# A change to a kernel

A Trainium2 kernel in raw Bass. Each change is traced through the code before it is run; then its result is given, and at the end why.

## The inputs

The reference program's inputs, by name, type and shape:

~~~text
x: float32 [8, 64, 512]
ctx_1024: float32 [8, 1601, 512]
mask_SxS2_ik0: int32 [64, 1601]
L0_xattn_Wq: float32 [512, 512]
L0_xattn_Wk: float32 [512, 512]
L0_xattn_Wv: float32 [512, 512]
L0_xattn_gru_wih: float32 [1536, 512]
L0_xattn_gru_whh: float32 [1536, 512]
L0_xattn_gru_bih: float32 [1536]
L0_xattn_gru_bhh: float32 [1536]
L0_xattn_slot_norm_w: float32 [512]
L0_xattn_input_norm_w: float32 [512]
L0_attn_ln_w: float32 [512]
L0_attn_ln_b: float32 [512]
L0_attn_A_log: float32 [512, 16]
L0_attn_B_mat: float32 [512, 16]
L0_attn_C_mat: float32 [512, 16]
L0_attn_D_vec: float32 [512]
L0_attn_out_w: float32 [512, 512]
L0_attn_out_b: float32 [512]
L0_attn_ln2_w: float32 [512]
L0_attn_ln2_b: float32 [512]
L0_attn_ffn1_w: float32 [2048, 512]
L0_attn_ffn1_b: float32 [2048]
L0_attn_ffn2_w: float32 [512, 2048]
L0_attn_ffn2_b: float32 [512]
L0_ffn_conv_w: float32 [512, 512, 3]
L0_ffn_conv_b: float32 [512]
L0_ffn_wqkv: float32 [1536, 512]
L0_ffn_bqkv: float32 [1536]
L0_ffn_wo: float32 [512, 512]
L0_ffn_bo: float32 [512]
L0_ffn_ln1_g: float32 [512]
L0_ffn_ln1_b: float32 [512]
L0_ffn_gate_w: float32 [512, 8]
L0_ffn_gate_b: float32 [8]
L0_ffn_w1: float32 [8, 512, 2048]
L0_ffn_b1: float32 [8, 2048]
L0_ffn_w2: float32 [8, 2048, 512]
L0_ffn_b2: float32 [8, 512]
L0_ffn_ln2_g: float32 [512]
L0_ffn_ln2_b: float32 [512]
L1_xattn_Wq: float32 [512, 512]
L1_xattn_bq: float32 [512]
L1_xattn_Wk: float32 [512, 512]
L1_xattn_bk: float32 [512]
L1_xattn_Wv: float32 [512, 512]
L1_xattn_bv: float32 [512]
L1_xattn_Wo: float32 [512, 512]
L1_xattn_bo: float32 [512]
L1_attn_Wq: float32 [512, 512]
L1_attn_bq: float32 [512]
L1_attn_Wk: float32 [512, 512]
L1_attn_bk: float32 [512]
L1_attn_Wv: float32 [512, 512]
L1_attn_bv: float32 [512]
L1_attn_Wo: float32 [512, 512]
L1_attn_bo: float32 [512]
L1_ffn_router_w: float32 [512, 8]
L1_ffn_w1: float32 [8, 512, 2048]
L1_ffn_w2: float32 [8, 2048, 512]
~~~

## The kernel

This version passes the check below. Parts that the changes do not touch are left out, as marked.

~~~python
import numpy as np
import concourse.bass as bass
from concourse import mybir
from contextlib import ExitStack, contextmanager
FP32, BF16, I32 = mybir.dt.float32, mybir.dt.bfloat16, mybir.dt.int32
FP32R = mybir.dt.float32r
ALU, ACT, AX = mybir.AluOpType, mybir.ActivationFunctionType, mybir.AxisListType
B, S, D = 8, 64, 512
T = B * S
P = 128
KC = D // P
M = 1601
MT = -(-M // P)
MP = MT * P
MLAST = M - (MT - 1) * P
HALF = [(0, 6), (6, MT - 6)]
H, HD = 16, 32
# ... lines 18 to 20 left out
CAP = T // E_
N_STATE = 16
RING = 4
MB = MP // 4
NEG = -1e30
AHEAD = 100
S1_TILES = ["wq", "wk", "wv"] + [f"{w}{g}" for g in (0, 2, 1) for w in ("whh", "wih")]
SMALL = [f"s1.{n}" for n in S1_TILES]
SMALL += ["s2.out"] + [f"s2.{w}{j}" for j in range(FS) for w in ("ffn1_", "ffn2_")]
SMALL += [f"s3.conv{k}" for k in range(3)] + ["s3.wq", "s3.wk", "s3.wv", "s3.wo"]
SMALL += ["s4.wq", "s4.wk", "s4.wv", "s4.wo", "s5.wq", "s5.wk", "s5.wv", "s5.wo"]
AT = {n: i for i, n in enumerate(SMALL)}
# ... lines 33 to 39 stand in the diff
    _n += _w
NVEC = _n
ROWS = [("gate_b", 8), ("bv3", D), ("bv4", D), ("bv5", D), ("iota_slot", D), ("iota_e", 4 * E_), ("in_last", 1)]
RAT, _n = {}, 0
for _k, _w in ROWS:
    RAT[_k] = _n
    _n += _w
NROW = _n
# ... lines 48 to 50 left out
        self.at, self.per = {}, {}
# ... lines 52 to 60 left out
    def step(self, name=None, by=1):
        return self.load(self.own_key, name, by)
    def same(self, name, other=None):
        self.new.at[name] = self.new.at[other] if other else (self.own_key, self.count[self.own_key], self.inside)
    def done(self, name, back=0):
        key, n, loop = self.marks.at.get(name, (self.own_key, 1, None))
        per, reps = self.marks.per.get((loop, key), (0, 1))
        if loop is None:
            return self.sems[key], n
        if loop == self.inside:
            assert n - per * back >= 0, (name, n, per)
            return self.sems[key], n - per * back + self.i * per
        return self.sems[key], n + per * (reps - 1)
# ... lines 74 to 81 left out
        self.new.at[name] = (key, self.count[key], loop)
    def own(self):
        n = self.count.get(self.own_key, 0)
        if self.inside is not None:
            n = n + self.i * self.marks.per.get((self.inside, self.own_key), (0, 1))[0]
        return self.sems[self.own_key], n
    @contextmanager
    def loop(self, eng, name, reps):
        before = dict(self.count)
# ... lines 91 to 104 left out
def build(nc, marks, new, t, stages=(1, 2, 3, 4, 5, 6)):
    ctx = ExitStack()
    with ctx:
        address = {}
        def sb(name, shape, dt=FP32):
            address[name] = nc.sbuf_base
            return ctx.enter_context(nc.sbuf_tensor(name, shape, dt))
        def part(name, of, k=0, n=D):
            return nc.alloc_sbuf_tensor_at(name, [P, KC, n], FP32R, offset=address[of] + round(4 * k * KC * D))
        X = sb("X", [P, KC, T])
        TS = [sb(f"T{k}", [P, KC, T]) for k in range(6)]
        ring = [sb(f"ring{s}", [P, KC, D]) for s in range(RING)]
        RA, RB, RC = (sb(n, [P, MT * D]) for n in ("RA", "RB", "RC"))
        n0 = HALF[0][1]
# ... lines 119 to 129 left out
        rows = sb("rows", [P, NROW])
# ... lines 131 to 135 left out
        rstd = sb("rstd", [P, T])
# ... lines 137 to 141 left out
        maskneg = sb("maskneg", [P, MP], BF16)
# ... lines 143 to 148 left out
        CL = [part("C_low0", "RA", 0, n0 * P), part("C_low1", "RA", n0 * P / D, HALF[1][1] * P)]
        CH = [part("C_high0", "T4", 0, n0 * P), part("C_high1", "T0", 0, HALF[1][1] * P)]
# ... lines 151 to 160 left out
        PS = ctx.enter_context(nc.psum_tensor("PS", [P, 8, 512], FP32))
        def v(name, c=0):
            k = VAT[name] + c
            return vec[:, k:k + 1]
        def row(name, n):
            return rows[:, RAT[name]:RAT[name] + n]
        sems = {n: ctx.enter_context(nc.semaphore(n)) for n in sem_names()}
        block = ctx.enter_context(nc.Block())
        def bank(k, n=512):
            return PS[:, k, 0:n]
# ... lines 171 to 189 left out
        slot, before, place = {}, {}, 0
        last = [None] * RING
        for name, tile in order:
            if tile is None:
                place = -(-place // RING) * RING
# ... lines 195 to 230 left out
        def linear_pe(pe, at, tag, terms, banks, outs, after=(), chunks=None):
# ... lines 232 to 275 left out
        def by_group(a):
# ... lines 277 to 283 left out
        def norm_mean(pe, at, tag, x, after, k0=0):
# ... lines 285 to 294 left out
        def norm_scale(pe, at, tag, k0=0):
# ... lines 296 to 301 left out
        def norm_root(act, at, tag, eps):
            act.wait_ge(*at.done(f"{tag}.var"))
            act.activation(RSTD, PS[:, 6, P:2 * P], ACT.Sqrt, bias=v(eps)).then_inc(*at.step(f"{tag}.root"))
        def norm_act(act, at, tag, eps, xc):
            act.activation(unread[:, :], C["ident"][:, 0:1], ACT.Sqrt).then_inc(*at.step())
            for c in range(KC):
                act.wait_ge(*at.done(f"{tag}.centred.{c}"))
                act.activation(TS[5][:, c, :], xc[:, c, :], ACT.Square).then_inc(*at.step(f"{tag}.square.{c}"))
            norm_root(act, at, tag, eps)
        def norm_centre(dve, at, tag, x, xc, k0=0):
# ... lines 312 to 314 left out
            for c in range(KC):
                dve.tensor_tensor(by_group(xc[:, c, :]), by_group(x[:, c, :]), spread(k0), ALU.subtract).then_inc(*at.step(f"{tag}.centred.{c}"))
# ... lines 317 to 319 left out
        def norm_apply(dve, at, tag, xc, y, w=None, b=None, k0=0):
            dve.wait_ge(*at.done(f"{tag}.scale"))
# ... lines 322 to 332 left out
        def norm_dve(dve, at, tag, x, y, w=None, b=None, xc=None, k0=0):
# ... lines 334 to 367 left out
        def s1_pool(pool, at):
# ... lines 369 to 392 left out
            pool.wait_ge(*at.done("s1.wk"))
# ... lines 394 to 399 left out
            for it in range(3):
                L, N = f"s1.{it}", f"s1.{it + 1}"
# ... lines 402 to 441 left out
        def s1_pe(pe, at):
# ... lines 443 to 458 left out
            def product(oc):
                if oc == 0:
                    pe.wait_ge(*at.done("s1.wq"))
                    pe.wait_ge(*at.done("s1.wk"))
# ... lines 463 to 478 left out
            for it in range(3):
# ... lines 480 to 496 left out
                def transposes(b, h):
# ... lines 498 to 507 left out
                    mm.then_inc(*at.step(f"{L}.T{h}.{b}"))
# ... lines 509 to 530 left out
                def turn(b):
# ... lines 532 to 554 left out
                def recurrent(k, between=None):
                    w, tag, banks, first, last = GRU[k]
                    xh, xl, ready = (SLH, SLL, "state") if w[:3] == "whh" else (SNH, SNL, "update")
                    pe.wait_ge(*at.done(f"{L}.{w}.low"))
                    for oc in range(KC):
# ... lines 560 to 565 left out
                        for c in range(KC):
                            if oc == 0 and tag == "r":
                                pe.wait_ge(*at.done(f"{L}.{ready}.low{c}"))
# ... lines 569 to 618 left out
        def s1_act(act, at):
            def product_out(oc):
                act.wait_ge(*at.done(f"s1.G.{oc}"))
                act.activation(wt("s1.0.G")[:, oc, :], bank(PBANK[oc]), ACT.Copy, scale=v("slot_w", oc)).then_inc(*at.step(f"s1.G.{oc}.out"))
            def merged_out(j, kcs):
                g = GATES[j]
                for kc in kcs:
# ... lines 626 to 630 left out
                    act.activation(SPARE[j][kc], bank(MBANK[j][kc]).rearrange("p (c k) -> p c k", c=KC), ACT.Copy,
                                   scale=v("in_w", kc)).then_inc(*at.step(f"s1.m{g}.{kc}.out"))
# ... lines 633 to 635 left out
            def q_out(L, oc):
                act.wait_ge(*at.done(f"{L}.q.{oc}"))
                act.activation(SN[:, oc, :], bank(oc), ACT.Copy, scale=inws[:, oc:oc + 1]).then_inc(*at.step(f"{L}.q.{oc}.out"))
            def squares(b, h):
# ... lines 640 to 643 left out
                for m in range(m0, m0 + mt):
                    act.activation(unused[m % 2], cn(0, m), ACT.Square, accum_out=ssq[:, 0, m:m + 1]).then_inc(*at.step(f"s1.0.ssq.{b}"))
# ... lines 646 to 659 left out
            for it in range(3):
# ... lines 661 to 672 left out
                act.activation(rstd[:, :], bank(6), ACT.Sqrt, bias=v("eps6")).then_inc(*at.step(f"{L}.rms.root"))
                for oc in (1, 2, 3):
                    q_out(L, oc)
                def scores_out(b, h):
                    m0, mt = HALF[h]
                    act.wait_ge(*at.done(f"{L}.S{h}.{b}"))
                    if b:
                        act.wait_ge(*at.done(f"{L}.T{h}.{b - 1}"))
# ... lines 681 to 697 left out
                def high(k):
# ... lines 699 to 786 left out
            dve.tensor_tensor(kconv[:, :, 0:1], kconv[:, :, 0:1], vec[:, VAT["D"]:VAT["D"] + 4].unsqueeze(2), ALU.add).then_inc(*at.step("s2.response"))
            dve.wait_ge(*at.own())
        def s1_dve(dve, at):
# ... lines 790 to 794 left out
            def squares(b, h):
# ... lines 796 to 799 left out
                for m in range(m0, m0 + mt):
                    dve.wait_ge(*at.own())
                    dve.scalar_tensor_tensor(out=unused[2], in0=cn(1, m), scalar=1.0, in1=cn(1, m), op0=ALU.mult, op1=ALU.mult,
                                             accum_out=ssq[:, 1, m:m + 1]).then_inc(*at.step())
# ... lines 804 to 817 left out
            for it in range(3):
# ... lines 819 to 883 left out
                def low(k):
                    w = f"{L}.{GRU[k][0]}"
                    dve.wait_ge(*at.done(w + ".high"))
                    dve.tensor_tensor(ring_part[slot[w]][:, :, :], wt(w)[:, :, :], GH[k % 2][:, :, :].bitcast(FP32),
                                      ALU.subtract).then_inc(*at.step(w + ".low"))
# ... lines 889 to 897 left out
                for b in range(PAIRS):
# ... lines 899 to 911 left out
                    if b == PAIRS - 2:
                        if it == 0:
                            dve.wait_ge(*at.done(f"s1.m{GATES[1]}.stored"))
                        for c in range(KC):
                            dve.wait_ge(*at.done(f"{L}.state.high{c}"))
                            dve.tensor_tensor(SLL[:, c, :], SL[:, c, :], SLH[:, c, :].bitcast(FP32), ALU.subtract).then_inc(*at.step(f"{L}.state.low{c}"))
# ... lines 918 to 929 left out
                for c in range(KC):
                    dve.wait_ge(*at.done(f"{L}.update.high{c}"))
                    dve.tensor_tensor(SNL[:, c, :], UP[:, c, :], SNH[:, c, :].bitcast(FP32), ALU.subtract).then_inc(*at.step(f"{L}.update.low{c}"))
# ... lines 933 to 965 left out
        def expert_pe(pe, at, tag, w, ahead=None, between=None, turned={}):
            def hidden(s, k):
                pe.wait_ge(*at.done(w(k) + ".low"))
                for oc in range(KC):
# ... lines 970 to 973 left out
                    if (s, oc) in turned:
                        pe.wait_ge(*at.done(turned[s, oc]))
# ... lines 976 to 979 left out
            def output(s, k):
                pe.wait_ge(*at.done(w(k) + ".low"))
                for oc in range(KC):
                    if s == 0 and bank_reader.get(4 + oc):
                        pe.wait_ge(*at.done(bank_reader[4 + oc]))
                    for c in range(KC):
                        if oc == 0:
                            pe.wait_ge(*at.done(f"{tag}.h{s}.{c}.low"))
# ... lines 988 to 1002 left out
        def expert_high(act, at, w, k, ahead=None):
# ... lines 1004 to 1008 left out
            act.activation(high_at(k)[:, :, :], wt(w(k))[:, :, :], ACT.Copy).then_inc(*at.step(w(k) + ".high"))
        def expert_low(eng, at, w, k):
            eng.wait_ge(*at.done(w(k) + ".high"))
            eng.tensor_tensor(ring_part[slot[w(k)]][:, :, :], wt(w(k))[:, :, :], high_at(k)[:, :, :].bitcast(FP32),
                              ALU.subtract).then_inc(*at.step(w(k) + ".low"))
        def expert_act(act, at, tag, w, func, bias, raw, made, ahead=None, w_ahead=None, between=None):
            for k, x in enumerate(EXPERT):
# ... lines 1016 to 1028 left out
                for oc in range(KC):
                    act.wait_ge(*at.done(f"{tag}.h{s}.{oc}"))
                    if s:
                        act.wait_ge(*at.done(f"{tag}.h{s - 1}.{oc}.low"))
                    elif ahead:
                        act.wait_ge(*at.done(f"{ahead}.h3.{oc}.low"))
                    act.activation(raw[:, oc, :], bank(oc), func, bias=bias(4 * s + oc)).then_inc(*at.step())
                    act.activation(HH[s % 2][:, oc, :], bank(oc), func, bias=bias(4 * s + oc)).then_inc(*at.step(f"{tag}.h{s}.{oc}.out"))
                if between and k in between:
                    between[k]()
        def expert_dve(dve, at, tag, w, raw, made, between=None):
            for k, x in enumerate(EXPERT):
                if k + 1 < len(EXPERT) and k + 1 >= made:
                    expert_low(dve, at, w, k + 1)
                if x[0] == "a":
                    s = int(x[1])
                    for oc in range(KC):
                        dve.wait_ge(*at.done(f"{tag}.h{s}.{oc}.out"))
                        dve.tensor_tensor(HL[s % 2][:, oc, :], raw[:, oc, :], HH[s % 2][:, oc, :].bitcast(FP32),
                                          ALU.subtract).then_inc(*at.step(f"{tag}.h{s}.{oc}.low"))
                if between and k in between:
                    between[k]()
        def split_act(act, at, tag, x, ready, b):
            for c in range(KC):
                act.wait_ge(*at.done(f"{ready}.{c}"))
                act.activation(XH[:, c, :], x[:, c, :], ACT.Identity, bias=v(b, c)).then_inc(*at.step(f"{tag}.high{c}"))
        def split_dve(dve, at, tag, x, b):
            for c in range(KC):
                dve.wait_ge(*at.done(f"{tag}.high{c}"))
# ... lines 1058 to 1097 left out
        def s2_act(act, at):
# ... lines 1099 to 1102 left out
            act.activation(RSTD2, RSTD2, ACT.Sqrt, bias=v("eps5")).then_inc(*at.step("s2.ln1.root"))
            diagonals_act(act, at, range(EARLY, len(lag_groups)))
            for c in CONV_PE:
                act.wait_ge(*at.done(f"s2.lags.{c}.{S // LAGS - 1}"))
                n = pe_from[c] * S
                act.activation(Y2[:, c, n:T], bank(c)[:, n:T], ACT.Silu).then_inc(*at.step())
# ... lines 1109 to 1181 left out
        def values_of(pe, at, tag, V, bp):
            for g in range(KC):
# ... lines 1184 to 1190 left out
                mm.then_inc(*at.step(f"{tag}.T{bp}.{g}"))
# ... lines 1192 to 1194 left out
            for g in range(KC):
                pe.wait_ge(*at.done(f"{tag}.T{bp}.{g}.out"))
# ... lines 1197 to 1202 left out
        def attn_act(act, at, tag):
            def exps(bp):
                act.wait_ge(*at.done(f"{tag}.sub{bp}"))
                act.activation(raw5[bp % 2], raw5[bp % 2], ACT.Exp, scale=HD ** -0.5).then_inc(*at.step(f"{tag}.exp{bp}"))
            exps(0)
            exps(1)
            for bp in range(NBP):
                for g in range(KC):
                    act.wait_ge(*at.done(f"{tag}.T{bp}.{g}"))
                    if bp:
                        act.wait_ge(*at.done(f"{tag}.O{bp - 1}"))
                    act.activation(PT[:, g, :], bank(4 + g % 3), ACT.Copy).then_inc(*at.step(f"{tag}.T{bp}.{g}.out"))
                if bp + 2 < NBP:
                    exps(bp + 2)
        def attn_dve(dve, at, tag, O, mask, values):
            def maxima(bp):
                x, m = raw5[bp % 2], peak[bp % 2]
                ps = PS[:, 0:G, 0:KC * S].rearrange("p a (g k) -> p a g k", k=S)
                dve.wait_ge(*at.done(f"{tag}.S{bp}"))
                if bp >= 2:
                    dve.wait_ge(*at.done(f"{tag}.p{bp - 2}"))
                if mask:
                    dve.tensor_tensor(x.rearrange("p (a g) k -> p a (g k)", a=G), PS[:, 0:G, 0:KC * S],
                                      causal.rearrange("p g k -> p (g k)").unsqueeze(1).broadcast_to([P, G, KC * S]), ALU.add).then_inc(*at.step(f"{tag}.raw{bp}"))
                    dve.wait_ge(*at.own())
                    dve.tensor_reduce(m, x, AX.X, ALU.max).then_inc(*at.step())
                    dve.wait_ge(*at.own())
                    dve.tensor_tensor(x, x, m.unsqueeze(2).broadcast_to([P, H, S]), ALU.subtract).then_inc(*at.step(f"{tag}.sub{bp}"))
                    return
                dve.tensor_reduce(m.rearrange("p (a g) -> p a g", a=G), ps, AX.X, ALU.max).then_inc(*at.step())
                dve.wait_ge(*at.own())
                dve.tensor_tensor(x.rearrange("p (a g) k -> p a g k", a=G), ps,
                                  m.rearrange("p (a g) -> p a g", a=G).unsqueeze(3).broadcast_to([P, G, KC, S]), ALU.subtract).then_inc(*at.step(f"{tag}.sub{bp}"))
                at.same(f"{tag}.raw{bp}", f"{tag}.sub{bp}")
            def normalise(bp):
# ... lines 1238 to 1243 left out
                if bp >= 2:
                    dve.wait_ge(*at.done(f"{tag}.T{bp - 2}.3"))
# ... lines 1246 to 1264 left out
        def values_pe(pe, at, tag, w, x, banks, tts=range(T // P)):
# ... lines 1266 to 1277 left out
        def values_dve(dve, at, tag, V, bias, banks, tts=range(T // P)):
            for tt in tts:
                dve.wait_ge(*at.done(f"{tag}.{tt}"))
                dve.tensor_tensor(V[:, tt, :], bank(banks[tt % len(banks)]), row(bias, D), ALU.add).then_inc(*at.step(f"{tag}.{tt}.out"))
# ... lines 1282 to 1316 left out
        def gate_dve(dve, at, tag, bias, k):
            bc = lambda a: a.unsqueeze(2).broadcast_to([P, 4, E_])
            dve.wait_ge(*at.done(f"{tag}.logits"))
            dve.tensor_tensor(ga, gate_logits(k), row(bias, E_).unsqueeze(1).broadcast_to([P, 4, E_]), ALU.add).then_inc(*at.step(f"{tag}.logits.out"))
# ... lines 1321 to 1330 left out
        def high_part(act, at, w, high):
            act.wait_ge(*at.done(w))
            act.activation(high[:, :, :], wt(w)[:, :, :], ACT.Copy).then_inc(*at.step(w + ".high"))
        def low_part(eng, at, w, high):
            eng.wait_ge(*at.done(w + ".high"))
            eng.tensor_tensor(ring_part[slot[w]][:, :, :], wt(w)[:, :, :], high[:, :, :].bitcast(FP32), ALU.subtract).then_inc(*at.step(w + ".low"))
        def inner(xp, c):
            return xp[:, c, :, 1:S + 1]
        def linear3_pe(pe, at, tag, w, banks):
            pe.wait_ge(*at.done(w + ".low"))
            for oc in range(KC):
                if bank_reader.get(banks[oc]):
                    pe.wait_ge(*at.done(bank_reader[banks[oc]]))
                for c in range(KC):
                    if oc == 0:
                        pe.wait_ge(*at.done(f"s3.x3.low{c}"))
# ... lines 1347 to 1350 left out
        def s3_pool(pool, at):
# ... lines 1352 to 1366 left out
            pool.dma_start(PB, gates_out.unsqueeze(0).broadcast_to([P, E_, T])).then_inc(*at.load("gates_spread", "s3.pb"))
            for i in range(1, E_):
                expert_low(pool, at, MOE(i), 0)
        def s3_pe(pe, at):
# ... lines 1371 to 1384 left out
            pe.wait_ge(*at.done("s3.conv0.low"))
            for c in range(KC):
                pe.wait_ge(*at.done(f"s3.xp.low{c}"))
# ... lines 1388 to 1390 left out
            for k in (1, 2):
                pe.wait_ge(*at.done(f"s3.conv{k}.low"))
# ... lines 1393 to 1426 left out
        def s3_act(act, at):
# ... lines 1428 to 1430 left out
            for c in range(KC):
                act.wait_ge(*at.done(f"s3.ln.done.{c}"))
                act.activation(inner(XPH, c), TS[0][:, c, :].rearrange("p (b s) -> p b s", b=B), ACT.Copy).then_inc(*at.step(f"s3.xp.high{c}"))
            high_part(act, at, "s3.wq", W3H["s3.wq"])
            high_part(act, at, "s3.wk", W3H["s3.wk"])
            for c in range(KC):
                act.wait_ge(*at.done(f"s3.cv.{c}"))
                act.activation(X3[:, c, :], bank(c), ACT.Identity, bias=v("conv_b", c)).then_inc(*at.step())
                act.activation(X3H[:, c, :], bank(c), ACT.Identity, bias=v("conv_b", c)).then_inc(*at.step(f"s3.cv.{c}.out"))
# ... lines 1440 to 1454 left out
        def s3_dve(dve, at):
            def padded_low(c):
                dve.wait_ge(*at.done(f"s3.xp.high{c}"))
                dve.tensor_tensor(inner(XPL, c), TS[0][:, c, :].rearrange("p (b s) -> p b s", b=B), inner(XPH, c).bitcast(FP32),
                                  ALU.subtract).then_inc(*at.step(f"s3.xp.low{c}"))
            norm_centre(dve, at, "s3.ln", X, TS[0])
            norm_inverse(dve, at, "s3.ln")
            dve.wait_ge(*at.done("s3.ln.scale"))
            for c in range(KC):
                dve.tensor_tensor(by_group(TS[0][:, c, :]), by_group(TS[0][:, c, :]), spread(4), ALU.mult).then_inc(*at.step(f"s3.ln.done.{c}"))
# ... lines 1465 to 1468 left out
            for c in range(KC):
                dve.wait_ge(*at.done(f"s3.cv.{c}.out"))
                dve.tensor_tensor(X3L[:, c, :], X3[:, c, :], X3H[:, c, :].bitcast(FP32), ALU.subtract).then_inc(*at.step(f"s3.x3.low{c}"))
# ... lines 1472 to 1484 left out
            for i in range(E_):
# ... lines 1486 to 1489 left out
                for c in range(KC):
                    dve.wait_ge(*at.done(f"{L}.y{c}"))
                    to = tmp if i else acc
# ... lines 1493 to 1505 left out
            for c in range(KC):
                dve.tensor_tensor(X[:, c, :], X[:, c, :], acc[:, c, :], ALU.add).then_inc(*at.step(f"x3.{c}"))
            at.same("x3")
        KT = RC[:, 0:KC * MP].rearrange("p (g m) -> p g m", g=KC)
# ... lines 1510 to 1515 stand in the diff
        turned = [PTs[:, 0:4, :], PTs[:, 4:8, :],
                  TS[5][:, 2, :].rearrange("p (m q) -> p m q", q=P), TS[5][:, 3, :].rearrange("p (m q) -> p m q", q=P)]
        least4 = [[misc[:, 4 + 4 * a + 2 * q:6 + 4 * a + 2 * q] for q in (0, 1)] for a in (0, 1)]
        total4 = [[misc[:, 12 + 2 * a + q:13 + 2 * a + q] for q in (0, 1)] for a in (0, 1)]
        TG = [(k, min(4, MT - k)) for k in range(0, MT, 4)]
        NG = len(TG)
        BLOCKS = KC * NG * 2
        TBANK = [4, 5, 7]
        BY_DVE = [5, 7]
        SCALE = HD ** -0.5
        W4 = {}
        if 4 in stages:
# ... lines 1528 to 1533 stand in the diff
            pool.memset(KT[:, :, n0 * P + M1:MP], 0.0).then_inc(*at.step("s4.pad"))
            for b in range(B):
                N, L = f"s4.{b}", f"s4.{b - 1}"
                m0, mt = HALF[0]
# ... lines 1538 to 1543 left out
                pool.tensor_copy(CH[0][:, :, :], CT[0][:, :, :]).then_inc(*at.step(f"{N}.high0"))
                pool.wait_ge(*at.own())
                pool.tensor_tensor(CL[0][:, :, :], CT[0][:, :, :], CH[0][:, :, :].bitcast(FP32), ALU.subtract).then_inc(*at.step(f"{N}.low0"))
                m0, mt = HALF[1]
                if b:
                    pool.wait_ge(*at.done(f"{L}.t{BLOCKS - 1}"))
                pool.dma_start(CT[1][:, :, :], t["ctxT"][b, :, :, m0 * P:(m0 + mt) * P]).then_inc(*at.load("ctxT_loaded01", f"{N}.ct1"))
        def s4_pe(pe, at):
            norm_pe(pe, at, "s4.ln", X, chunk_steps("x3.") if 3 in stages else ["x"])
            linear_pe(pe, at, "s4.q", [("s4.wq", N4)], (0, 1, 2, 3), range(KC), chunks="s4.ln.done")
# ... lines 1554 to 1559 stand in the diff
                for oc in range(KC):
                    for j in (0, 1):
                        n = 2 * oc + j
                        m = slice(*KCOLS[h][j])
                        w = m.stop - m.start
                        if n >= 4:
                            pe.wait_ge(*at.done(f"{N}.K{h}.{n - 4}.out"))
                        elif h:
                            pe.wait_ge(*at.done(f"{N}.K0.{n + 4}.out"))
# ... lines 1569 to 1578 stand in the diff
                m0, mt = HALF[h]
                for j in js:
                    if j >= 2:
                        pe.wait_ge(*at.done(f"{N}.V{h}.{j - 2}.out"))
                    elif h:
                        pe.wait_ge(*at.done(f"{N}.V0.{HALF[0][1] - 2 + j}.out"))
                    elif b:
                        pe.wait_ge(*at.done(f"s4.{b - 1}.t{BLOCKS - 2 + j}.out"))
                    for c in range(KC):
                        k, m = 4 + (m0 + j) % 2, slice(j * P, (j + 1) * P)
                        pe.matmul(bank(k), CH[h][:, c, m], wvh[:, c, :], start=(c == 0), stop=False)
                        pe.matmul(bank(k), CH[h][:, c, m], wvl[:, c, :], start=False, stop=False)
                        mm = pe.matmul(bank(k), CL[h][:, c, m], wvh[:, c, :], start=False, stop=(c == KC - 1))
                    mm.then_inc(*at.step(f"{N}.V{h}.{j}"))
                if js[-1] == mt - 1:
                    at.same(f"{N}.V{h}", f"{N}.V{h}.{mt - 1}")
            def scores(b, g, h):
                N = f"s4.{b}"
                if g == 0 and h == 0:
# ... lines 1598 to 1613 stand in the diff
                s = (g * NG + k) * 2 + q
                if s == 2:
                    if b:
                        pe.wait_ge(*at.done(f"s4.{b - 1}.t{BLOCKS - 3}.out"))
                else:
                    free = f"{N}.t{s - 3}.out" if s >= 3 else f"{N}.V1.{HALF[1][1] - 1}.out"
                    for due in at.last(free, *([f"{N}.p{g}.{q}"] if k == 0 else [])):
                        pe.wait_ge(*due)
                for j in range(n):
                    mm = pe.transpose(PS[:, TBANK[s % 3], j * P:(j + 1) * P], prob[2 * (g % 2) + q][:, (m0 + j) * P:(m0 + j + 1) * P], C["ident"])
                mm.then_inc(*at.step(f"{N}.t{s}"))
            def values(b, g, k):
                N = f"s4.{b}"
                m0, n = TG[k]
                s = (g * NG + k) * 2
                if k == 0 and (g or b):
                    pe.wait_ge(*at.done(f"{N}.o{g - 1}.out" if g else f"s4.{b - 1}.o{KC - 1}.out"))
                for due in at.last(f"{N}.t{s}.out", f"{N}.t{s + 1}.out"):
# ... lines 1632 to 1640 stand in the diff
                vals(b, 0, range(HALF[0][1]))
                keys(b, 1)
                vals(b, 1, range(0, 1))
                scores(b, 0, 0)
                vals(b, 1, range(1, 4))
                scores(b, 0, 1)
                vals(b, 1, range(4, HALF[1][1]))
# ... lines 1648 to 1667 left out
            N = f"s4.{B - 1}"
# ... lines 1669 to 1674 left out
        def turn_wait(eng, at, b, s):
            eng.wait_ge(*at.done(f"s4.{b}.t{s}"))
            n = TG[s % (2 * NG) // 2][1]
            return turned[s % 4][:, 0:n, :], PS[:, TBANK[s % 3], 0:n * P].rearrange("p (m q) -> p m q", q=P)
        def s4_act(act, at):
            norm_act(act, at, "s4.ln", "eps5", TS[0])
            act.wait_ge(*at.done("s4.wk"))
            if before_wk_high:
                act.wait_ge(*at.done(before_wk_high + ".used"))
            act.activation(W4["wk"][0][:, :, :], wt("s4.wk")[:, :, :], ACT.Copy).then_inc(*at.step("s4.wk.high"))
            linear_out(act, at, "s4.q", (0, 1, 2, 3), range(KC), lambda ps, c: act.activation(Q4[:, c, :], ps, ACT.Identity, bias=v("bq4", c)))
            act.wait_ge(*at.done("s4.wv"))
            act.activation(W4["wv"][0][:, :, :], wt("s4.wv")[:, :, :], ACT.Copy).then_inc(*at.step("s4.wv.high"))
            act.wait_ge(*at.done("s4.flag"))
            def keys_out(b, h):
                N = f"s4.{b}"
                m0, mt = HALF[h]
                for n in range(8):
# ... lines 1693 to 1699 stand in the diff
            def exps(b, g, q):
                N = f"s4.{b}"
                x = prob[2 * (g % 2) + q]
                act.wait_ge(*at.done(f"{N}.m{g}.1.{q}"))
                act.activation(x, x, ACT.Exp, bias=least4[g % 2][q][:, 1:2], scale=-1.0,
                               accum_out=total4[g % 2][q]).then_inc(*at.step(f"{N}.exp{g}.{q}"))
            def turn_out(b, s):
                to, of = turn_wait(act, at, b, s)
                act.activation(to, of, ACT.Copy).then_inc(*at.step(f"s4.{b}.t{s}.out"))
# ... lines 1709 to 1719 left out
        def s4_dve(dve, at):
# ... lines 1721 to 1724 left out
            dve.wait_ge(*at.own())
            dve.tensor_scalar(maskneg[:, :], keep, -NEG, NEG, ALU.mult, ALU.add).then_inc(*at.step())
            dve.tensor_reduce(flag, keep, AX.X, ALU.max).then_inc(*at.step("s4.flag"))
            norm_dve(dve, at, "s4.ln", X, N4, xc=N4)
            for w in ("wk", "wv"):
                dve.wait_ge(*at.done(f"s4.{w}.high"))
# ... lines 1731 to 1746 stand in the diff
                dve.reciprocal(sm, sm).then_inc(*at.step())
                dve.wait_ge(*at.own())
                dve.tensor_scalar(x, x, sm, flag, ALU.mult, ALU.mult).then_inc(*at.step(f"s4.{b}.p{g}.{q}"))
            def values_in(b, h, js):
                N = f"s4.{b}"
                m0, mt = HALF[h]
                for j in js:
                    dve.wait_ge(*at.done(f"{N}.V{h}.{j}"))
                    dve.tensor_tensor(VT[:, m0 + j, :], bank(4 + (m0 + j) % 2), row("bv4", D), ALU.add).then_inc(*at.step(f"{N}.V{h}.{j}.out"))
                    if h == 0 and j < KC:
                        dve.wait_ge(*at.done(f"{N}.high1.{j}"))
                        dve.tensor_tensor(CL[1][:, j, :], CT[1][:, j, :], CH[1][:, j, :].bitcast(FP32), ALU.subtract).then_inc(*at.step(f"{N}.low1"))
            def turn_out(b, s):
                to, of = turn_wait(dve, at, b, s)
                dve.tensor_copy(to, of).then_inc(*at.step(f"s4.{b}.t{s}.out"))
            def out(b, g):
                N = f"s4.{b}"
# ... lines 1764 to 1795 stand in the diff
                    turn_out(b, g * 2 * NG + BY_DVE[1])
                    if g + 1 < KC:
                        normalise(b, g + 1, 1)
                out(b, KC - 1)
            for c in range(KC):
                dve.wait_ge(*at.done(f"s4.wo_.{c}"))
                dve.scalar_tensor_tensor(out=X[:, c, :], in0=bank(c), scalar=v("bo4", c), in1=X[:, c, :],
                                             op0=ALU.add, op1=ALU.add).then_inc(*at.step(f"s4.wo_.{c}.out"))
            at.same("x4", "s4.wo_.3.out")
        N5, Q5, K5, V5, O5 = TS[0], TS[1], TS[2], TS[3], TS[4]
        trig = RC[:, 4200:4200 + 2 * T].rearrange("p (a s) -> p a s", a=2)
        def rotate_pe(pe, at, tag, x, of, cs, k0):
            for c in cs:
                pe.wait_ge(*at.done(f"{of}.{c}.out"))
# ... lines 1810 to 1859 left out
                dve.scalar_tensor_tensor(out=X[:, c, :], in0=bank(c), scalar=v("bo5", c), in1=X[:, c, :],
                                             op0=ALU.add, op1=ALU.add).then_inc(*at.step(f"s5.o.{c}.out"))
# ... lines 1862 to 1877 left out
        def s6_pe(pe, at):
# ... lines 1879 to 1908 left out
            turn = [0]
# ... lines 1910 to 2003 left out
        def s6_dve(dve, at):
# ... lines 2005 to 2039 left out
            for tt in range(4):
                dve.tensor_scalar(SELR[:, tt, :], row("iota_slot", D), slot6[:, tt:tt + 1], None, ALU.is_equal).then_inc(*at.step(f"s6.sel{tt}"))
# ... lines 2042 to 2069 left out
        def _(sync):
# ... lines 2071 to 2073 left out
            for name, tile in order:
# ... lines 2075 to 2086 left out
                    source = t["tiles"][tile] if isinstance(tile, int) else scratch[("s1.G", "s1.m0", "s1.m1", "s1.m2").index(tile)]
# ... lines 2088 to 2098 left out
                else:
                    for n, (j, x, k) in enumerate(ORDER6):
                        if n < AHEAD6:
                            sync.wait_ge(*at.done(home6[n][2]))
                        else:
                            jj, xx, kk = ORDER6[n - AHEAD6]
                            sync.wait_ge(*at.done(f"s6.w{jj}.{xx}.{kk}.used"))
# ... lines 2106 to 2121 left out
        def _(act):
            at = Steps(sems, "scalar_done", marks, new)
            act.wait_ge(*at.done("x"))
            act.activation(rstd[:, 2 * P:2 * P + 1], C["ident"][:, 0:1], ACT.Copy).then_inc(*at.step(by=AHEAD))
# ... lines 2126 to 2145 left out
def _tiles(w, n=None):
    a, b = w.shape[0] // D, w.shape[1] // D
    return w.reshape(a, KC, P, b, D).transpose(0, 3, 2, 1, 4).reshape(a * b, P, KC, D)
def layout(i):
    f = lambda n: np.asarray(i[n])
    feat = lambda a: a.reshape(T, D).T.reshape(KC, P, T).transpose(1, 0, 2)
    ctx = np.zeros((B, MP, D), np.float32)
    ctx[:, :M] = f("ctx_1024")
    g, a0, f0 = "L0_xattn_", "L0_attn_", "L0_ffn_"
    tiles = [f(g + "Wq"), f(g + "Wk"), f(g + "Wv")]
    for k in (0, 2, 1):
        tiles += [f(g + "gru_whh")[k * D:(k + 1) * D].T, f(g + "gru_wih")[k * D:(k + 1) * D].T]
    tiles += [f(a0 + "out_w").T]
    for j in range(FS):
# ... lines 2160 to 2166 stand in the diff
               ln_b=a0 + "ln_b", D=a0 + "D_vec", out_b=a0 + "out_b", ln2_w=a0 + "ln2_w", ln2_b=a0 + "ln2_b",
               ffn1_b=a0 + "ffn1_b", ffn2_b=a0 + "ffn2_b", conv_b=f0 + "conv_b", bqkv=f0 + "bqkv", bo3=f0 + "bo",
# ... lines 2169 to 2174 stand in the diff
                           rep(np.arange(D, dtype=np.float32)), rep(np.tile(np.arange(E_, dtype=np.float32), 4)),
                           (np.arange(P)[:, None] < MLAST).astype(np.float32)], axis=1)
    gates = np.stack([f(f0 + "gate_w").reshape(KC, P, E_), f("L1_ffn_router_w").reshape(KC, P, E_)]).transpose(2, 0, 1, 3)
    gates = np.pad(gates.reshape(P, -1), ((0, 0), (0, HD - E_)))
    abc = np.stack([f(a0 + n).reshape(KC, P, N_STATE) for n in ("A_log", "B_mat", "C_mat")]).transpose(2, 0, 1, 3).reshape(P, 3, -1)
    r = np.arange(P)
    rot = np.zeros((P, P), np.float32)
    rot[r[1::2], r[::2]] = -1
    rot[r[::2], r[1::2]] = 1
    squares = np.stack([np.eye(P), np.full((P, P), 1 / D), np.ones((P, P)), np.where(r[None] % S <= r[:, None] % S, 0, NEG), np.where(r[None] % S <= r[:, None] % S, 0, NEG),
                        r[:, None] < r[None], rot]).astype(np.float32)
    ang = np.outer(np.arange(S, dtype=np.float32), (1.0 / np.float32(10000.0) ** (np.arange(0, HD, 2, dtype=np.float32) / HD)))
    ang = np.tile(ang[:, (r % HD) // 2].T, (1, B)).astype(np.float32)
    mask = np.zeros((P, MP), np.int32)
# ... lines 2189 to 2192 left out
        "tiles": np.stack([_tiles(w)[0] for w in tiles]),
# ... lines 2194 to 2214 left out
~~~

## The check

Each version is built for the chip and then run in the instruction-level simulator with its race detector on. The run must end, and the outputs must be finite and agree with the reference within bounds. A version can fail by a data race, a semaphore race, a deadlock, NaN or inf, wrong values, a read of memory that it has not written, or a refusal by the build. The simulator fills memory that was never written with NaN and refuses most reads of bytes that still belong to an earlier tile. The race detector takes semaphore waits and drains, with what follows from them, as order. Queue order serves between TensorE's matmuls and transposes, except in the row-tile case below; on another engine it does not order a compute instruction's write after an earlier compute instruction's read, whatever the distance. It also counts as data races, when nothing orders them, two engines on one PSUM bank and 32-partition quadrant, reads included; two matmuls from different row tiles of one tiling mode into one bank and quadrant; and two Pool instructions in which different Q7 cores both read or both write the same 16 partitions, the cores being counted from each operand's start partition. A wait on an engine's compute instruction covers its earlier compute instructions. Most reads of SBUF or PSUM bytes last written under another tensor's name are refused, padding included.

## Change 1, to the kernel above

~~~diff
--- before.py
+++ after.py
@@ -33,7 +33,7 @@
 VECS = [("slot_w", 4), ("in_w", 4), ("bih", 12), ("bhh", 12), ("ln_w", 4), ("ln_b", 4), ("D", 4), ("out_b", 4),
         ("ln2_w", 4), ("ln2_b", 4), ("ffn1_b", 16), ("ffn2_b", 4), ("conv_b", 4), ("bqkv", 12), ("bo3", 4),
         ("ln1_g", 4), ("ln1_b", 4), ("ln2_g", 4), ("ln2b3", 4), ("b1", 16 * E_), ("b2", 4 * E_),
-        ("bq4", 4), ("bk4", 4), ("bo4", 4), ("bq5", 4), ("bk5", 4), ("bo5", 4), ("eps5", 1), ("eps6", 1)]
+        ("bq4", 4), ("bk4", 4), ("bk4s", 4), ("bo4", 4), ("bq5", 4), ("bk5", 4), ("bo5", 4), ("eps5", 1), ("eps6", 1)]
 VAT, _n = {}, 0
 for _k, _w in VECS:
     VAT[_k] = _n
@@ -1510,6 +1510,7 @@
         VT = RB[:, 0:MT * D].rearrange("p (m d) -> p m d", d=D)
         N4, Q4, O4 = TS[0], TS[2], TS[3]
         QS = TS[1][:, 3, 0:KC * S].rearrange("p (g q) -> p g q", g=KC)
+        QSB = TS[1][:, 3, KC * S:2 * KC * S].rearrange("p (g q) -> p g q", g=KC)
         keep, flag = PTs[:, :, :].rearrange("p m k -> p (m k)"), misc[:, 0:1]
         ra_pr = RA[:, KC * n0 * P:KC * n0 * P + 2 * MP].rearrange("p (a m) -> p a m", a=2)
         prob = [PR[:, 0, :], PR[:, 1, :], ra_pr[:, 0, :], ra_pr[:, 1, :]]
@@ -1528,6 +1529,11 @@
             W4 = {"wk": (ring_part[slot["s4.wo"]], ring_part[slot["s4.wk"]]), "wv": (ring_part[slot["s4.wq"]], ring_part[slot["s4.wv"]])}
         M1 = (M - HALF[1][0] * P + 1) // 2 * 2
         KCOLS = [[(0, n0 * S), (n0 * S, n0 * P)], [(0, HALF[1][1] * S), (HALF[1][1] * S, M1)]]
+        def head4(g, p, u):
+            return 8 * (g // 2) + 4 * u + 2 * (g % 2) + p
+        def scored(r):
+            w0, w1 = n0 * S, HALF[1][1] * S
+            return [(r * w0, w0), (n0 * P + r * w1, w1)]
         def s4_pool(pool, at):
             if 3 in stages:
                 pool.wait_ge(*at.done("s3.x5"))
@@ -1554,6 +1560,11 @@
             for due in at.last("s4.wk.low", "s4.wv.low", *(f"s4.q.{c}.out" for c in range(KC))):
                 pe.wait_ge(*due)
             (wkh, wkl), (wvh, wvl) = W4["wk"], W4["wv"]
+            def key_columns(w, c, oc, h):
+                if h and oc == KC - 1:
+                    row = w[:, c, :]
+                    return bass.AP(row.tensor, row.offset + D - S, [row.ap[0], [S - D, 2], [1, S]])
+                return w[:, c, oc * P + h * S:(oc + 1) * P + h * S]
             def keys(b, h):
                 N = f"s4.{b}"
                 pe.wait_ge(*at.done(f"{N}.low{h}"))
@@ -1569,10 +1580,10 @@
                         elif b:
                             pe.wait_ge(*at.done(f"s4.{b - 1}.m{KC - 1}.1.{n // 2}"))
                         for c in range(KC):
-                            f = slice(oc * P, (oc + 1) * P)
-                            pe.matmul(bank(n % 4, w), wkh[:, c, f], CH[h][:, c, m], start=(c == 0), stop=False)
-                            pe.matmul(bank(n % 4, w), wkh[:, c, f], CL[h][:, c, m], start=False, stop=False)
-                            mm = pe.matmul(bank(n % 4, w), wkl[:, c, f], CH[h][:, c, m], start=False, stop=(c == KC - 1))
+                            high, low = key_columns(wkh, c, oc, h), key_columns(wkl, c, oc, h)
+                            pe.matmul(bank(n % 4, w), high, CH[h][:, c, m], start=(c == 0), stop=False)
+                            pe.matmul(bank(n % 4, w), high, CL[h][:, c, m], start=False, stop=False)
+                            mm = pe.matmul(bank(n % 4, w), low, CH[h][:, c, m], start=False, stop=(c == KC - 1))
                         mm.then_inc(*at.step(f"{N}.K{h}.{n}"))
             def vals(b, h, js):
                 N = f"s4.{b}"
@@ -1598,16 +1609,17 @@
                     pe.wait_ge(*at.done(f"{N}.qs"))
                     pe.wait_ge(*at.done("s4.pad"))
                     pe.wait_ge(*at.done(f"{N}.K1.7.out"))
-                for turn, heads in enumerate(((0, 1, 2, 3), (1, 0, 3, 2))):
-                    for a in heads:
-                        q, jj = a // 2, (a % 2) ^ turn
-                        if not turn and a % 2 == 0 and (g or h):
-                            pe.wait_ge(*at.done(f"{N}.m{g}.0.{q}" if h else f"{N}.m{g - 1}.1.{q}"))
-                        r, j = slice(a * HD, (a + 1) * HD), 2 * h + jj
-                        mm = pe.matmul(PS[(a % 2) * S:(a % 2 + 1) * S, 2 * q + jj, 0:MB], QS[r, g, :], KT[r, g, j * MB:(j + 1) * MB],
-                                       start=True, stop=True)
-                        if turn and a % 2 == 0:
-                            mm.then_inc(*at.step(f"{N}.S{g}.{h}.{q}"))
+                for p in (0, 1):
+                    if g or h:
+                        pe.wait_ge(*at.done(f"{N}.m{g}.0.{p}" if h else f"{N}.m{g - 1}.1.{p}"))
+                    for late, (m, w) in enumerate(scored(h)):
+                        for u in (0, 1):
+                            block = 4 * (g // 2) + 2 * u + g % 2
+                            place = (block - late) % 8
+                            r = slice(place % 2 * S + p * HD, place % 2 * S + (p + 1) * HD)
+                            mm = pe.matmul(PS[u * S:(u + 1) * S, 2 * p + late, 0:w], (QSB if late else QS)[r, place // 2, :], KT[r, place // 2, m:m + w],
+                                           start=True, stop=True)
+                    mm.then_inc(*at.step(f"{N}.S{g}.{h}.{p}"))
             def transposes(b, g, k, q):
                 N = f"s4.{b}"
                 m0, n = TG[k]
@@ -1632,9 +1644,11 @@
                     pe.wait_ge(*due)
                 for j in range(n):
                     for q in (0, 1):
-                        f = (2 * g + q) * S
-                        mm = pe.matmul(PS[q * S:(q + 1) * S, 6, 0:P], VT[:, m0 + j, f:f + S], turned[(s + q) % 4][:, j, :],
-                                       start=(m0 + j == 0), stop=(m0 + j == MT - 1))
+                        f = [slice(head4(g, q, u) * HD, (head4(g, q, u) + 1) * HD) for u in (0, 1)]
+                        for u in (0, 1):
+                            a = 2 * q + u
+                            mm = pe.matmul(PS[a * HD:(a + 1) * HD, 6, 0:P], VT[:, m0 + j, f[u]], turned[(s + q) % 4][:, j, :],
+                                           start=(m0 + j == 0), stop=(m0 + j == MT - 1))
                 mm.then_inc(*at.step(f"{N}.v{g}.{k}"))
             keys(0, 0)
             for b in range(B):
@@ -1693,7 +1707,7 @@
                     c0, c1 = KCOLS[h][n % 2]
                     act.wait_ge(*at.done(f"{N}.K{h}.{n}"))
                     act.activation(KT[:, n // 2, m0 * P + c0:m0 * P + c1], bank(n % 4, c1 - c0),
-                                       ACT.Identity, bias=v("bk4", n // 2)).then_inc(*at.step(f"{N}.K{h}.{n}.out"))
+                                       ACT.Identity, bias=v("bk4s" if h else "bk4", n // 2)).then_inc(*at.step(f"{N}.K{h}.{n}.out"))
                     if h == 0 and n >= KC:
                         act.wait_ge(*at.done(f"{N}.ct1"))
                         act.activation(CH[1][:, n - KC, :], CT[1][:, n - KC, :], ACT.Copy).then_inc(*at.step(f"{N}.high1.{n - KC}"))
@@ -1731,16 +1745,17 @@
                 dve.tensor_tensor(W4[w][1][:, :, :], wt(f"s4.{w}")[:, :, :], W4[w][0][:, :, :].bitcast(FP32), ALU.subtract).then_inc(*at.step(f"s4.{w}.low"))
             for c in range(KC):
                 dve.wait_ge(*at.done(f"s4.q.{c}.out"))
-            def maxima(b, g, h, q):
+            def maxima(b, g, h):
                 N, a = f"s4.{b}", g % 2
-                dve.wait_ge(*at.done(f"{N}.S{g}.{h}.{q}"))
-                if h:
-                    dve.wait_ge(*at.done(f"{N}.m{g}.0.{q}"))
-                cols = slice(2 * h * MB, 2 * (h + 1) * MB)
-                dve.tensor_tensor_reduce(out=prob[2 * a + q][:, cols].rearrange("p (j m) -> p j m", m=MB),
-                                         in0=PS[:, 2 * q:2 * q + 2, 0:MB], in1=maskneg[:, cols].rearrange("p (j m) -> p j m", m=MB),
-                                         scale=-SCALE, scalar=least4[a][q][:, 0:1] if h else 3e38, op0=ALU.add, op1=ALU.min,
-                                         accum_out=least4[a][q][:, h:h + 1]).then_inc(*at.step(f"{N}.m{g}.{h}.{q}"))
+                for late, (m, w) in enumerate(scored(h)):
+                    for p in (0, 1):
+                        low = least4[a][p]
+                        dve.wait_ge(*at.done(f"{N}.S{g}.{h}.{p}"))
+                        if h or late:
+                            dve.wait_ge(*at.done(f"{N}.m{g}.{h}.{p}" if late else f"{N}.m{g}.0.{p}"))
+                        dve.tensor_tensor_reduce(out=prob[2 * a + p][:, m:m + w], in0=PS[:, 2 * p + late, 0:w], in1=maskneg[:, m:m + w],
+                                                 scale=-SCALE, scalar=low[:, 1 - late:2 - late] if h or late else 3e38, op0=ALU.add, op1=ALU.min,
+                                                 accum_out=low[:, late:late + 1]).then_inc(*at.step(f"{N}.m{g}.{h}.{p}"))
             def normalise(b, g, q):
                 x, sm = prob[2 * (g % 2) + q], total4[g % 2][q]
                 dve.wait_ge(*at.done(f"s4.{b}.exp{g}.{q}"))
@@ -1764,32 +1779,32 @@
                 dve.wait_ge(*at.done(f"{N}.v{g}.{NG - 1}"))
                 for q in (0, 1):
                     for r in (0, 1):
-                        k = q * S + r * HD
+                        k = (2 * q + r) * HD
                         dve.tensor_copy(O4[k:k + HD, g, b * S:(b + 1) * S], PS[k:k + HD, 6, r * S:(r + 1) * S]).then_inc(*at.step(f"{N}.o{g}.out"))
             for b in range(B):
                 if b:
                     dve.wait_ge(*at.done(f"s4.{b - 1}.S3.1.1"))
-                dve.tensor_copy(QS, Q4[:, :, b * S:(b + 1) * S]).then_inc(*at.step(f"s4.{b}.qs"))
+                q4 = Q4[:, :, b * S:(b + 1) * S]
+                dve.tensor_copy(QS, q4).then_inc(*at.step())
+                dve.tensor_copy(QSB[0:S, :, :], q4[S:P, :, :]).then_inc(*at.step())
+                dve.tensor_copy(QSB[S:P, 0:KC - 1, :], q4[0:S, 1:KC, :]).then_inc(*at.step())
+                dve.tensor_copy(QSB[S:P, KC - 1, :], q4[0:S, 0, :]).then_inc(*at.step(f"s4.{b}.qs"))
                 values_in(b, 0, range(HALF[0][1]))
                 values_in(b, 1, range(0, 1))
-                maxima(b, 0, 0, 0)
-                maxima(b, 0, 0, 1)
+                maxima(b, 0, 0)
                 values_in(b, 1, range(1, 4))
-                maxima(b, 0, 1, 0)
-                maxima(b, 0, 1, 1)
+                maxima(b, 0, 1)
                 values_in(b, 1, range(4, 6))
                 normalise(b, 0, 0)
                 normalise(b, 0, 1)
                 values_in(b, 1, range(6, HALF[1][1]))
                 for g in range(KC):
                     if g + 1 < KC:
-                        maxima(b, g + 1, 0, 0)
-                        maxima(b, g + 1, 0, 1)
+                        maxima(b, g + 1, 0)
                     if g:
                         out(b, g - 1)
                     if g + 1 < KC:
-                        maxima(b, g + 1, 1, 0)
-                        maxima(b, g + 1, 1, 1)
+                        maxima(b, g + 1, 1)
                     turn_out(b, g * 2 * NG + BY_DVE[0])
                     if g + 1 < KC:
                         normalise(b, g + 1, 0)
@@ -2160,7 +2175,8 @@
         tiles += [f(a0 + "ffn1_w")[j * D:(j + 1) * D].T, f(a0 + "ffn2_w")[:, j * D:(j + 1) * D].T]
     tiles += [f(f0 + "conv_w")[:, :, k].T for k in range(3)]
     tiles += [f(f0 + "wqkv")[k * D:(k + 1) * D].T for k in range(3)] + [f(f0 + "wo").T]
-    tiles += [f("L1_xattn_" + n) for n in ("Wq", "Wk", "Wv", "Wo")] + [f("L1_attn_" + n).T for n in ("Wq", "Wk", "Wv", "Wo")]
+    by_group = f("L1_xattn_Wo").reshape(2, 2, 2, 2, HD, D).transpose(0, 2, 3, 1, 4, 5).reshape(D, D)
+    tiles += [f("L1_xattn_" + n) for n in ("Wq", "Wk", "Wv")] + [by_group] + [f("L1_attn_" + n).T for n in ("Wq", "Wk", "Wv", "Wo")]
     experts = lambda w1, w2: np.stack([np.concatenate([(_tiles(w1[x]) if ab == "a" else _tiles(w2[x]))[int(s):int(s) + 1]
                                        for ab, s in ("a0", "a1", "b0", "a2", "b1", "a3", "b2", "b3")]) for x in range(E_)])
     src = dict(slot_w=g + "slot_norm_w", in_w=g + "input_norm_w", bih=g + "gru_bih", bhh=g + "gru_bhh", ln_w=a0 + "ln_w",
@@ -2169,6 +2185,7 @@
                ln1_g=f0 + "ln1_g", ln1_b=f0 + "ln1_b", ln2_g=f0 + "ln2_g", ln2b3=f0 + "ln2_b", b1=f0 + "b1", b2=f0 + "b2",
                bq4="L1_xattn_bq", bk4="L1_xattn_bk", bo4="L1_xattn_bo", bq5="L1_attn_bq", bk5="L1_attn_bk", bo5="L1_attn_bo")
     eps = {"eps5": np.full((P, 1), 1e-5, np.float32), "eps6": np.full((P, 1), 1e-6, np.float32)}
+    eps["bk4s"] = np.roll(f("L1_xattn_bk"), -S).reshape(-1, P).T
     vecs = np.concatenate([eps[n] if n in eps else f(src[n]).reshape(-1, P).T for n, _ in VECS], axis=1)
     rep = lambda a: np.broadcast_to(a, (P, a.shape[-1]))
     rows = np.concatenate([rep(f(f0 + "gate_b")), rep(f(f0 + "bqkv")[2 * D:]), rep(f("L1_xattn_bv")), rep(f("L1_attn_bv")),
~~~

### Trace

1. Hunks in order.
 - VECS gains ("bk4s", 4), so `vec` grows 4 fp32 columns.
 - QSB is a view of TS[1] chunk 3, columns 256:512, beside QS at 0:256.
 - `head4` and `scored` are new index helpers.
 - `key_columns` gives the stationary slice of wkh/wkl for K; for h=1 it is shifted by 64, with a hand-built AP for oc=3.
 - `scores` is reordered: PE tiles of 64 output partitions, 32 rows, banks 2p+late, semaphores S{g}.{h}.{p}.
 - `values` issues four 32-partition outputs in bank 6.
 - `keys_out` takes bias bk4s for h=1.
 - `maxima` makes four reductions per (g,h).
 - `out` copies with k=(2q+r)*HD.
 - The qs copies go from one to four.
 - Host: Wo rows are permuted; bk4s is a rolled bias.

2. Sizes. MT=13, MP=1664, HALF=[(0,6),(6,7)] if n0=6, which the line `HALF = [(0, 6), (6, MT - 6)]` gives. MB=416. w0=384, w1=448. scored(0)=[(0,384),(768,448)]; scored(1)=[(384,384),(1216,448)]. These four cover 0:384, 384:768, 768:1216, 1216:1664, all of MP. Each is at most 512 fp32, one bank.

3. Does h=0 of scores read the second half of KT? Yes, columns 768:1216 are from K half 1. `scores(b,0,0)` comes after `keys(b, 1)` and waits `K1.7.out` at g=0,h=0, so all K is present. The pad covers n0*P+M1 : MP; M1=(1601-768+1)//2*2=834, so 1602:1664 is zero. Column 1601 comes from the keys as before. The wait on s4.pad stands.

4. Key layout. For h=1, place block oc holds features oc*128+64 to +192, i.e. 64-blocks 2oc+1 and 2oc+2. For oc=3: blocks 7 and 0. Place i holds block (i+1)%8. In scores, late=1: place=(block-1)%8, which holds block. Good. Bias: np.roll(bk,-64)[i]=bk[i+64]; it agrees.

5. The AP for oc=3: `row = w[:, c, :]`, offset + 448, then [S-D,2]=[-448,2], [1,64]. Element 448..511, then 0..63. The order is block 7, block 0: matches step 4. Legality: dim 0 is row.ap[0], the partition step; later dims stay in the row of chunk c. Step -448 fits 16 bits. Two free dims on the stationary operand are fine, and fast weight load concerns non-fp32 only. Does `bass.AP(tensor, offset, list)` carry the dtype? The tensor is FP32R through `ring_part`, and the AP constructor order tensor, offset, ap is as the AP is described. Would a slice h*S at oc<3 exceed D? oc=2: 320:448, fine.

6. QSB. Place i of QSB must be block (i+1)%8 of q. Place 2c (partitions 0:64 of chunk c) is block 2c+1 = q4[64:128, c]: first copy `QSB[0:S] <- q4[S:P]`. Place 2c+1 is block 2c+2 = q4[0:64, c+1] for c<3: second copy. Place 7 is block 0: third copy. All correct. Single-input copies with partition offset 0/64 are quadrant-aligned, and have one SBUF input each.

7. Does anything else live in TS[1][:,3,256:512]? QS already used the first 256 columns of the same chunk; other users of TS[1] in stage 4 may sit in lines left out (1510 to 1525 shows turned in TS[5], O4=TS[3], Q4=TS[2], N4=TS[0]; line 150 shows CH[0] at T4 with 4*768=3072 columns, thus T4 and half of T5, ending before TS[5] chunk 2 at 1024; T5 chunks 0,1 are columns 0..1023: 3072-2048=1024). CH[1] is at T0 with KC*896=3584 columns: T0 takes 2048, T1 takes 1536. 1536 is exactly chunk 3's start, so chunk 3 (1536:2048) is free of it. VT is in RB. PTs and PR are placed in omitted lines. The new half is beyond CH[1], and T2 begins at 2048. Another tenant in a left-out line cannot be settled.

8. Matmul dtype: does a name change matter? KT and QS are FP32 views, QSB the same. Read by PE after `{N}.qs`: the last copy increments the counted step, and a wait on an engine's compute instruction covers its earlier compute instructions. The overwrite of QSB at b waits `S3.1.1` of b-1, which is p=1, the last scores increment. PE completes in order. Closed.

9. Score tiles. For p, late, u: block=4(g//2)+2u+g%2; g=0: u=0 block 0, u=1 block 2. late=0: places 0 and 2, both partitions 0:32 + p*32. r start = (place%2)*64+p*32. Output start u*64, M=64 (QS[...] has 64 query columns), bank 2p+late. Both u use the same place parity, since block differs by 2. So within one bank both matmuls have the same row tile; late=1 parity differs, but goes to bank 2p+1. p changes row tile and bank. Different row tiles into one bank and quadrant: bank 2p+late always gets row p*32 + parity*64. Next g flips parity (g%2) in the same bank: row tile changes from one g to the next. Ordered? Before g+1,h=0,p, PE waits `m{g-1}.1.p` (of g), and that DVE reduction read the result. Within one g, h=0 to h=1 waits m{g}.0.p. Each m name's latest step must be late=1: `at.step(name)` with the same name twice records the later count presumably, as `{N}.o{g}.out` is used the same way for four copies. The p=0 wait covers m.0 late=1 p=0, whose count exceeds both late=0 steps. Closed. A K=32 by M=64 tile at row 96: outputs at 0 and 64. A 32-row × 64-column tile was used before (HD rows, S columns), also with row starts 0,32,64,96. Fine.

10. Are the semaphore order and blocking alive? PE p=1 for (g,h=1) waits m{g}.0.1, which DVE emits after S.0.0 and S.0.1. DVE order: late 0 p0, p1, late 1 p0, p1. DVE's first needs S0, then S1; PE's S1 needs prior m only. No cycle. At g≥1, DVE maxima(g,0) needs S{g}.0.p, which needs m{g-1}.1.p, emitted earlier.

11. Reader of K banks: keys(b+1,0) n<4 waits `m3.1.{n // 2}` of b: n=0,1 → p=0, banks 0,1; n=2,3 → p=1, banks 2,3. Bank 2p+late matches; m{..}.p's final step covers late=1. For the first trip g=0,h=0, K1.7.out covers earlier ACT reads of banks 0-3.

12. Reductions. low[:,0], low[:,1]: (h0,late0) initial 3e38 → col 0. (h0,late1): scalar=low[:,0:1], out low[:,1:2]. (h1,late0): scalar low[:,1:2] → col 0. (h1,late1): low[:,0:1] → col 1. Exp uses bias least4[...][:,1:2] after m{g}.1.q. Final min in column 1. The waits: late → `m{g}.{h}.{p}`, whose at.done lookup: marks hold the final count from an earlier pass, so would this wait name its own increment? `done` reads `self.marks.at`, while `step` writes `self.new.at`. marks comes from a previous pass, and stores the last count for the name. For late=1, at.done(m{g}.{h}.{p}) returns the count recorded last.

13. Which count is kept? The printed line `self.new.at[name] = (key, self.count[key], loop)` overwrites on every call, and `step` likely records the same way. Name `{N}.m{g}.{h}.{p}` is stepped at late=0 and again at late=1 by the same line. So marks hold the late=1 count. The late=1 wait precedes that step on the same DVE queue: with a starting count n, steps are p0:n+1, p1:n+2, p0:n+3, p1:n+4. The wait before n+3 asks for n+3. This would be a self-deadlock, unless the left-out line guards it by keeping the first. If the first were kept, the wait for late=1 would hold n+1, and other readers would be short.

14. Could marks be read live? `self.marks.at.get(name, (self.own_key, 1, None))` falls back to a default for unknown names, and PE waits on names stepped later by DVE, so marks come from a complete earlier pass. Lines 74 to 81, ahead of the assignment, are left out; a conditional there is not shown. Repeated names such as `s1.0.ssq.{b}` and `{N}.o{g}.out` want the last. So the DVE waits at b=0, g=0, h=0, late=1, p=0 for its own increment.

15. Remaining places. Values: head4(g,q,u)=8(g//2)+4u+2(g%2)+q; block*2+p with block=4(g//2)+2u+g%2 agrees. Output a=2q+u, transposed columns u*64; `out` reads PS[(2q+r)*32, r*64]. O4 row 32(2q+r): head (g//2,r,g%2,q). Wo reshape axes (g//2,u,g%2,p) transposed to (g//2,g%2,p,u): agrees. Four column tiles, full 128 rows, one row tile: legal, in separate quadrants.

16. Weighing: data, layout and banks hold. The wait in `maxima` for late=1 asks for the count that only the instruction behind it delivers. It is certain on every schedule and met at the first score pair. DVE should stall, then PE, then ACT. The forecast is a deadlock, with the unseen lines of `load` as the remaining doubt.

Verdict before the run: it deadlocks (chance of passing: 8 in 100).

### Result

The version was refused by the build.

~~~text
AssertionError: matmul: the stationary operand (lhsT) lowers to [[2048, 128], [-448, 2], [1, 64]], which must be a [K, M] pattern with exactly one free dimension (got 3 dims including the partition dim); slice or rearrange lhsT so its free dims merge (the compiler back end: "RHS AP can only have one free dimension")
  line 2144, in build: @block.tensor
  line 2152, in _: part(pe, at)
  line 1656, in s4_pe: keys(b, 1)
  line 1584, in keys: pe.matmul(bank(n % 4, w), high, CH[h][:, c, m], start=(c == 0), stop=False)
~~~

## Trying a fix

The build refuses the stationary operand of `keys(b, 1)`. In `[[2048, 128], [-448, 2], [1, 64]]`, 2048 is KC*D over 128 partitions; -448 is S-D, joining block 7 (columns 448:512) to block 0 (0:64). `key_columns` makes that pattern at h=1, oc=3, and its two free dimensions cannot merge. Step 5 wrongly allowed it. A repair can supply both blocks as single slices: two 64-column products, to partitions 0:64 and 64:128 of the same bank, keep the shifted layout without more memory. They run as FP32, since `values` already used 64-column FP32 tiles there. The low operand shares the slip. Separately, step 13's wait in `maxima` likely names its own increment (the recording guard is left out), so the first reduction gets its own name.

~~~diff
--- before.py
+++ after.py
@@ -1561,9 +1561,9 @@
                 pe.wait_ge(*due)
             (wkh, wkl), (wvh, wvl) = W4["wk"], W4["wv"]
-            def key_columns(w, c, oc, h):
+            def key_parts(oc, h):
                 if h and oc == KC - 1:
-                    row = w[:, c, :]
-                    return bass.AP(row.tensor, row.offset + D - S, [row.ap[0], [S - D, 2], [1, S]])
-                return w[:, c, oc * P + h * S:(oc + 1) * P + h * S]
+                    plain = lambda x: x.bitcast(FP32)
+                    return [(slice(0, S), slice(D - S, D), plain), (slice(S, P), slice(0, S), plain)]
+                return [(slice(0, P), slice(oc * P + h * S, (oc + 1) * P + h * S), lambda x: x)]
             def keys(b, h):
                 N = f"s4.{b}"
@@ -1581,8 +1581,9 @@
                             pe.wait_ge(*at.done(f"s4.{b - 1}.m{KC - 1}.1.{n // 2}"))
                         for c in range(KC):
-                            high, low = key_columns(wkh, c, oc, h), key_columns(wkl, c, oc, h)
-                            pe.matmul(bank(n % 4, w), high, CH[h][:, c, m], start=(c == 0), stop=False)
-                            pe.matmul(bank(n % 4, w), high, CL[h][:, c, m], start=False, stop=False)
-                            mm = pe.matmul(bank(n % 4, w), low, CH[h][:, c, m], start=False, stop=(c == KC - 1))
+                            for to, f, cast in key_parts(oc, h):
+                                ps, high, low = PS[to, n % 4, 0:w], cast(wkh[:, c, f]), cast(wkl[:, c, f])
+                                pe.matmul(ps, high, cast(CH[h][:, c, m]), start=(c == 0), stop=False)
+                                pe.matmul(ps, high, cast(CL[h][:, c, m]), start=False, stop=False)
+                                mm = pe.matmul(ps, low, cast(CH[h][:, c, m]), start=False, stop=(c == KC - 1))
                         mm.then_inc(*at.step(f"{N}.K{h}.{n}"))
             def vals(b, h, js):
@@ -1753,8 +1754,8 @@
                         dve.wait_ge(*at.done(f"{N}.S{g}.{h}.{p}"))
                         if h or late:
-                            dve.wait_ge(*at.done(f"{N}.m{g}.{h}.{p}" if late else f"{N}.m{g}.0.{p}"))
+                            dve.wait_ge(*at.done(f"{N}.m{g}.{h}.{p}.early" if late else f"{N}.m{g}.0.{p}"))
                         dve.tensor_tensor_reduce(out=prob[2 * a + p][:, m:m + w], in0=PS[:, 2 * p + late, 0:w], in1=maskneg[:, m:m + w],
                                                  scale=-SCALE, scalar=low[:, 1 - late:2 - late] if h or late else 3e38, op0=ALU.add, op1=ALU.min,
-                                                 accum_out=low[:, late:late + 1]).then_inc(*at.step(f"{N}.m{g}.{h}.{p}"))
+                                                 accum_out=low[:, late:late + 1]).then_inc(*at.step(f"{N}.m{g}.{h}.{p}" if late else f"{N}.m{g}.{h}.{p}.early"))
             def normalise(b, g, q):
                 x, sm = prob[2 * (g % 2) + q], total4[g % 2][q]
~~~

Every stationary slice now has one free dimension. The wrapped pair fills separate quadrants of one bank, so each half opens its own accumulation group, and the last matmul still signals K1.6 or K1.7. The `.early` name makes the late reduction wait on an earlier count, while other readers still get the final one. Remaining risks are an operand rule for the FP32 views and a clash in left-out lines; a pass is likelier than not. Chance of passing: 77 in 100.

The patched version passed the check.

The pass confirms that single slices satisfy the build and that the two-half product gives right values in the check; the patched version was not run on a chip. The wrapped block gives up FP32R and one matmul per term. "`values` already used 64-column FP32 tiles" holds before the change; the failing version has 32-column ones. The `.early` name rests on a guess at left-out lines, and no run tested it alone.

## Why change 1 failed

Outside DoubleRow, a stationary operand must lower to one partition dimension and one free dimension; the build's message states it for this operand. Two free dimensions of more than one element each merge only where the outer step equals the inner step times the inner count, and a range that wraps backwards cannot meet that. Before the change every key product took `slice(oc * P, (oc + 1) * P)`, one unbroken run, so the rule was never in question.

On a chip. The build refuses this version, so no program exists and nothing reaches a chip.

The trace in hindsight. Step 5 went wrong. It formed the exact pattern and then asserted "Two free dims on the stationary operand are fine", supported by no rule. Its talk of partition step, 16-bit step and fast weight load answered other questions. The printed code gave the warning: this is the one hand-built stationary pattern in the changed code, made because a slice cannot express the wrap.

Steps 12, 13 and 14 raised a separate fault: `maxima` waits at late = 1 on a name that the same call steps again afterwards. If the last count is kept, as `self.new.at[name]` suggests, the count asked for is the instruction's own. That deadlock was not run, because the build stopped first. The patched version rules it out by giving the late = 0 step the `.early` name and waiting on that. Step 10's "No cycle" overlooked this wait. Step 16 ranked the stall first, although a build refusal comes before any wait.

To carry over. When a change hands a matmul a new stationary pattern, hand-built or sliced, write out its [step, count] pairs and check that the free dimensions merge into one; a wrapped column range does not.
